# A change to a kernel

A Trainium2 kernel in Tile for eight cores. Each change is traced through the code before it is run; then its result is given, and at the end why.

## The inputs

From the reference program:

~~~python
kernel_name = 'mk_conv_seq_d1_conv_nhwc256_79adce'
def setup_float32(seed: int = 0):
    np.random.seed(seed)
    _w = jnp.asarray
    def _rec_inputs():
        import jax
        import jax.numpy as jnp
        _gk = jax.random.key(0)
        x = -0.0002928 + 1 * jax.random.normal(jax.random.fold_in(_gk, 1), (4, 64, 64, 256), jnp.float32)
        return x
    x = _rec_inputs()
    def _L0_conv_setup():
        import jax, jax.numpy as jnp
        import numpy as np
        key = jax.random.key(0)
        ks = jax.random.split(key, 8)
        B, W, H, C = (4, 64, 64, 256)
        C2 = C // 2
        s = 0.05
        x = jax.random.normal(ks[0], (B, W, H, C), dtype=jnp.float32)
        Wq = jax.random.normal(ks[1], (C, C2), dtype=jnp.float32) * s
        bq = jax.random.normal(ks[2], (C2,), dtype=jnp.float32) * s
        Wk = jax.random.normal(ks[3], (C, C2), dtype=jnp.float32) * s
        bk = jax.random.normal(ks[4], (C2,), dtype=jnp.float32) * s
        Wv = jax.random.normal(ks[5], (C, C), dtype=jnp.float32) * s
        bv = jax.random.normal(ks[6], (C,), dtype=jnp.float32) * s
        gamma = jnp.array([0.5], dtype=jnp.float32)
        return {'x': x, 'Wq': Wq, 'bq': bq, 'Wk': Wk, 'bk': bk, 'Wv': Wv, 'bv': bv, 'gamma': gamma}
    _L0_conv_all = _L0_conv_setup()
    _L0_conv_in = {k: v for k, v in _L0_conv_all.items() if k in ('Wq', 'bq', 'Wk', 'bk', 'Wv', 'bv', 'gamma', )}
    del _L0_conv_all
    return {
        "x": x,
        "L0_conv_Wq": _L0_conv_in["Wq"],
        "L0_conv_bq": _L0_conv_in["bq"],
        "L0_conv_Wk": _L0_conv_in["Wk"],
        "L0_conv_bk": _L0_conv_in["bk"],
        "L0_conv_Wv": _L0_conv_in["Wv"],
        "L0_conv_bv": _L0_conv_in["bv"],
        "L0_conv_gamma": _L0_conv_in["gamma"],
    }
def setup_inputs():
    return {k: jnp.asarray(v).astype(jnp.bfloat16) for k, v in setup_float32(0).items()}
~~~

## The kernel

This version passes the check below.

~~~python
from contextlib import ExitStack
from concourse import bass, masks, mybir
from concourse import replica_groups as RG
from concourse.libnrt import PhysicalAddress
F32 = mybir.dt.float32
I32 = mybir.dt.int32
BF16 = mybir.dt.bfloat16
ACTF = mybir.ActivationFunctionType
ALU = mybir.AluOpType
AX = mybir.AxisListType
ET = mybir.EngineType
CHUNKS = [(0, 512), (512, 512), (1024, 512), (1536, 256), (1792, 256)]
NP = 19
SUMLAG = 2.75
SPREAD = 3
S_MIN = 2.0**-80
S_MAX = 2.0**100
def input_shard_spec():
    return {"x": (("core_a", "core_b"), None, None, None)}
def _peer(arm, r):
    base = arm.logical - arm.logical % 8
    me = RG.logical_to_physical_core_id(arm.logical, arm.node_id_4)
    to = RG.logical_to_physical_core_id(base + r, arm.node_id_4)
    pa = PhysicalAddress.from_phys(to)
    mask = RG.get_dma_mask_from_physical(me, to)
    return dict(pid=pa.pnc, routing_id=arm.pa.rid, dma_engine_mask=mask)
def _n_engines(arm, src, dst):
    base = arm.logical - arm.logical % 8
    a = RG.logical_to_physical_core_id(base + src, arm.node_id_4)
    b = RG.logical_to_physical_core_id(base + dst, arm.node_id_4)
    return bin(RG.get_dma_mask_from_physical(a, b)).count("1")
def kernel(tc, ins, outs):
    nc = tc.nc
    x, out = ins["x"], outs[0]
    xf = x[:, :, :, :].flatten()
    nch = len(CHUNKS)
    h_v = nc.vector.partition_id() % 2
    slot_v = [h_v, 1 - h_v]
    h_a = nc.scalar.partition_id() % 2
    slot_a = [h_a, 1 - h_a]
    with (
        tc.sbuf_pool(name="const", bufs=1) as cp,
        tc.sbuf_pool(name="work", bufs=1) as wp,
        ExitStack() as main,
    ):
        ones = cp.tile([128, 512], BF16, name="ones")
        nc.vector.memset(ones[:], 1.0)
        one1 = cp.tile([1, 1], F32, name="one1")
        nc.vector.memset(one1[:], 1.0)
        ident = cp.tile([128, 128], BF16, name="ident")
        so = cp.tile([128, 2, 16, 128], BF16, name="so")
        xT = cp.tile([128, 2, 8, 2, 128], BF16, name="xT")
        xsrc = xf.rearrange("(c g k j e) -> c g k j e", c=128, g=2, k=2, j=8)
        xr = cp.tile([128, 2, 2, 1024], BF16, name="xr")
        xrsrc = xf.rearrange("(c g a k e) -> c g a k e", c=128, g=2, a=2, k=2)
        wqk = cp.tile([128, 2, 256], BF16, name="wqk")
        wv = cp.tile([128, 2, 256], BF16, name="wv")
        bqk = cp.tile([128, 256], BF16, name="bqk")
        bvt = cp.tile([128, 2], BF16, name="bvt")
        gam = cp.tile([128, 1], BF16, name="gam")
        gbv = cp.tile([128, 2], F32, name="gbv")
        gamf = cp.tile([128, 1], F32, name="gamf")
        tiny = cp.tile([128, 1], F32, name="tiny")
        with tc.high_priority():
            nc.gpsimd.dma_start(out=gam[:], in_=ins["L0_conv_gamma"][:].partition_broadcast(128))
            nc.gpsimd.dma_start(
                out=bvt[:], in_=ins["L0_conv_bv"][:].rearrange("(k p) -> p k", p=128), allow_slow_non_contiguous=True
            )
            masks.make_identity(nc, ident[:])
            nc.gpsimd.memset(tiny[:], 1e-35)
            nc.gpsimd.dma_start(out=bqk[:, 0:128], in_=ins["L0_conv_bq"][:].partition_broadcast(128))
        sh = cp.tile([128, 1], F32, name="sh")
        tl = cp.tile([1, 1], F32, name="tl")
        xn = cp.tile([128, 128], BF16, name="xn")
        for arm in tc.SwitchCoreId([ET.SP], n=128):
            k = arm.logical % 2
            for g in range(2):
                for j0 in range(0, 8, 4):
                    nc.sync.dma_start_transpose(
                        out=xT[:, g, j0 : j0 + 4].rearrange("p j k c -> p (j k) c"),
                        in_=xsrc[:, g, k, j0 : j0 + 4, :].rearrange("c j e -> c (j e)"),
                    )
            nc.sync.dma_start_transpose(out=xn[:], in_=xrsrc[:, 1, 1, k, 896:1024])
        def load_w(dst, name):
            nc.scalar.dma_start(out=dst, in_=ins[name][:, :].rearrange("(k p) d -> p k d", p=128))
        load_w(wqk[:, :, 128:256], "L0_conv_Wk")
        nc.scalar.dma_start(out=bqk[:, 128:256], in_=ins["L0_conv_bk"][:].partition_broadcast(128))
        load_w(wqk[:, :, 0:128], "L0_conv_Wq")
        load_w(wv[:], "L0_conv_Wv")
        nc.scalar.activation(out=tl[:], in_=one1[:], func=ACTF.Exp)
        Q = cp.tile([128, 16, 128], BF16, name="Q")
        Ks = cp.tile([128, 128], BF16, name="Ks")
        Ko, Kr = [cp.tile([128, 2, 8, 128], BF16, name=f"K{o}") for o in "or"]
        Vo, Vr = [cp.tile([128, 2, 4, 2, 256], BF16, name=f"V{o}") for o in "or"]
        wl = CHUNKS[-1][1]
        units = [(ci, 0, 2, 0, CHUNKS[ci][1]) for ci in range(nch - 2)]
        units += [(nch - 2, g, 1, 0, CHUNKS[-2][1]) for g in range(2)]
        units += [(nch - 1, 0, 1, 0, wl), (nch - 1, 1, 1, 0, 128), (nch - 1, 1, 1, 128, 64), (nch - 1, 1, 1, 192, 64)]
        part_w = [u[4] for u in units]
        part_w[-4:-2] = [128, 64]
        tail = len(units) - 5
        n_tail = sum(u[4] // w for u, w in zip(units[tail:], part_w[tail:]))
        recv = [cp.tile([128, 8, gn, cw], BF16, name=f"recv{i}") for i, (_, _, gn, _, cw) in enumerate(units)]
        lim = cp.tile([128, 16], F32, name="lim")
        flag = cp.tile([128, 16], BF16, name="flag")
        fall = cp.tile([128, 8, 16], BF16, name="fall")
        fint = cp.tile([128, 1], I32, name="fint")
        def kt(rho):
            return (Kr if rho // 8 % 2 else Ko)[:, rho // 16, rho % 8, :]
        def vt(rho):
            return (Vr if rho // 16 else Vo)[:, rho // 8 % 2, rho % 8 // 2, rho % 2, :]
        Qf = Q[:].rearrange("c j d -> c (j d)")
        ov = ovs = out[:, :, :, :].rearrange("b w h c -> b (w h c)").rearrange(
            "b (c g a k n) -> c b k g a n", c=128, g=2, a=2, k=2
        )
        with tc.collective(
            replica_groups=[list(range(8))],
            shared_outs=[Kr[:], Vr[:], fall[:]] + [t[:] for t in recv],
            sems=4 + len(units),
        ) as cc, tc.manual_schedule(engines={ET.PE, ET.DVE, ET.Activation}):
            early_t, early_p = ExitStack(), ExitStack()
            tp = early_t.enter_context(tc.psum_pool(name="early_t", bufs=4))
            qp = early_p.enter_context(tc.psum_pool(name="early_p", bufs=4, side="right"))
            def ps_t(shape, dt=F32):
                return tp.tile(shape, dt, name="t", tag="t", bufs=4)
            def ps_p(shape, dt=F32):
                return qp.tile(shape, dt, name="q", tag="q", bufs=4)
            def ps_e(shape, dt=F32):
                return pe.tile(shape, dt, name="e", tag="e", bufs=2)
            def ps_a(shape, dt=F32):
                return pa.tile(shape, dt, name="a", tag="a", bufs=2)
            warm = ps_t([128, 512])
            for i in range(6):
                nc.tensor.matmul(warm[:], lhsT=ones[:, 0:128], rhs=ones[:], start=True, stop=True)
            bb = bqk[:].rearrange("c (a d) -> c a d", a=2)
            def proj(ps, g, js, c0, c1):
                for i, j in enumerate(js):
                    for k in range(2):
                        nc.tensor.matmul(
                            ps[:, i, :],
                            lhsT=xT[:, g, j, k, :],
                            rhs=wqk[:, k, c0:c1],
                            start=k == 0,
                            stop=k == 1,
                        )
            def kput(ps, g, j0, nj):
                nc.vector.tensor_tensor(
                    out=Ko[:, bass.ds(slot_v[g], 1), j0 : j0 + nj, :].rearrange("c o j d -> c (o j) d"),
                    in0=ps,
                    in1=bb[:, 1:2, :].to_broadcast([128, nj, 128]),
                    op=ALU.add,
                )
            def qput(ps, g, q):
                i0 = g * 8 + 4 * q
                nc.vector.tensor_tensor(
                    out=Q[:, i0 : i0 + 4, :], in0=ps, in1=bb[:, 0:1, :].to_broadcast([128, 4, 128]), op=ALU.add
                )
            def qproj(g, q):
                ps = ps_a([128, 4, 128])
                proj(ps, g, range(4 * q, 4 * q + 4), 0, 128)
                qput(ps[:], g, q)
            vput = []
            def vproj(jp, e, dve=False, alloc=ps_a):
                ps = alloc([128, 2, 256])
                for jj in range(2):
                    for k in range(2):
                        nc.tensor.matmul(
                            ps[:, jj, :],
                            lhsT=wv[:, k, e * 128 : (e + 1) * 128],
                            rhs=xT[:, :, 2 * jp + jj, k, :],
                            start=k == 0,
                            stop=k == 1,
                        )
                jl = 2 * jp % 4
                dst = Vo[:, bass.ds((slot_v if dve else slot_a)[jp // 2], 1), jl : jl + 2, e, :].rearrange(
                    "p o j c -> p (o j) c"
                )
                if dve:
                    put = nc.vector.tensor_scalar(
                        out=dst, in0=ps[:], scalar1=gamf[:, 0:1], scalar2=gbv[:, e : e + 1],
                        op0=ALU.mult, op1=ALU.add,
                    )
                    if jp == 1:
                        tc.declare_no_dep(put.ins, vput[-1].ins, reason="the other half of d', whatever the slot")
                else:
                    put = nc.scalar.activation(
                        out=dst, in_=ps[:], func=ACTF.Identity, bias=gbv[:, e : e + 1], scale=gamf[:, 0:1]
                    )
                vput.append(put)
            def send_k():
                for arm in tc.SwitchCoreId([ET.Pool], n=128):
                    r = arm.logical % 8
                    for i in range(2):
                        cc.remote_dma(Kr[:, i], Ko[:, 1 - i], remote_sem=cc.sems[0], **_peer(arm, r ^ 1))
                    cc.wait_inc(cc.sems[0], 2 * _n_engines(arm, r ^ 1, r), acquire=[Kr[:]])
            def send_v():
                for arm in tc.SwitchCoreId([ET.Pool], n=128):
                    r = arm.logical % 8
                    for i in range(2):
                        cc.remote_dma(Vr[:, i], Vo[:, 1 - i], remote_sem=cc.sems[1], **_peer(arm, r ^ 1))
                    for a in range(2):
                        nc.gpsimd.dma_start(out=xr[:, :, a, :], in_=xrsrc[:, :, a, r % 2, :])
                    cc.wait_inc(cc.sems[1], 2 * _n_engines(arm, r ^ 1, r), acquire=[Vr[:]])
            mx = wp.tile([128, 1], BF16, name="mx")
            m1 = wp.tile([1, 1], BF16, name="m1")
            nshift = cp.tile([128, 1], F32, name="nshift")
            def kproj(g, q):
                ps = ps_p([128, 4, 128])
                proj(ps, g, range(4 * q, 4 * q + 4), 128, 256)
                kput(ps[:], g, 4 * q, 4)
                return ps
            nc.scalar.copy(out=gamf[:], in_=gam[:])
            nc.scalar.activation(out=gbv[:], in_=bvt[:], func=ACTF.Copy, scale=gamf[:, 0:1])
            psk = kproj(0, 0)
            psq = ps_p([128, 4, 128])
            proj(psq, 0, range(4), 0, 128)
            nc.vector.tensor_tensor(out=Ks[:], in0=psk[:, 0, :], in1=bb[:, 1, :], op=ALU.add)
            qput(psq[:], 0, 0)
            kproj(0, 1)
            psq = ps_p([128, 4, 128])
            proj(psq, 0, range(4, 8), 0, 128)
            pse = ps_t([128, 256])
            nc.tensor.matmul(pse[:], lhsT=Ks[:], rhs=Qf[:, 0:256], start=True, stop=True)
            nc.vector.reduce_max(out=mx[:], in_=pse[:], axis=AX.X)
            qput(psq[:], 0, 1)
            v00 = ps_t([128, 2, 256])
            psk = ps_p([128, 4, 128])
            proj(psk, 1, range(4), 128, 256)
            kput(psk[:], 1, 0, 4)
            vproj(0, 0, alloc=lambda shape: v00)
            vproj(0, 1, alloc=ps_t)
            psm = ps_t([1, 128], BF16)
            nc.tensor.transpose(out=psm[:], in_=mx[:], identity=ident[:])
            nc.vector.reduce_max(out=m1[:], in_=psm[:], axis=AX.X)
            psk = ps_p([128, 4, 128])
            proj(psk, 1, range(4, 8), 128, 256)
            kput(psk[:], 1, 4, 4)
            send_k()
            psb = ps_t([128, 1])
            vproj(1, 0, alloc=ps_p)
            nc.tensor.matmul(psb[:], lhsT=ones[0:1, 0:128], rhs=m1[:], start=True, stop=True)
            nc.vector.tensor_scalar(out=sh[:], in0=psb[:], scalar1=-2.0, scalar2=80.0, op0=ALU.mult, op1=ALU.add)
            nc.vector.tensor_scalar(out=nshift[:], in0=psb[:], scalar1=-1.0, scalar2=16.0, op0=ALU.mult, op1=ALU.add)
            nc.vector.tensor_tensor(out=nshift[:], in0=nshift[:], in1=sh[:], op=ALU.min)
            vproj(1, 1, True, alloc=ps_p)
            early_t.close()
            pe = main.enter_context(tc.psum_pool(name="pe", bufs=2))
            fill = [
                lambda: None,
                lambda: (vproj(2, 0, True), qproj(1, 0)),
                lambda: vproj(2, 1, True),
                lambda: vproj(3, 0, True),
                lambda: (vproj(3, 1, True), send_v()),
                lambda: qproj(1, 1),
            ]
            steps = []
            for ci, (n0, w) in enumerate(CHUNKS):
                T = 1024 // w
                for t in range(0, 32, T):
                    steps.append((ci, n0, w, T, t))
            P, acc, acs, pair, rinv = {}, {}, {}, {}, {}
            sfin = {}
            todo = []
            def emit_e(i):
                ci, n0, w, T, t = steps[i]
                ps = ps_e([128, T, w])
                for u in range(T):
                    nc.tensor.matmul(ps[:, u, :], lhsT=kt(t + u), rhs=Qf[:, n0 : n0 + w], start=True, stop=True)
                p = wp.tile([128, T, w], BF16, name="p", tag="p", bufs=NP)
                nc.scalar.activation(out=p[:], in_=ps[:], func=ACTF.Exp, bias=nshift[:, 0:1], scale=1.0)
                P[i] = p
                if t // T % 2:
                    todo.append((i + (4 if i < 12 else 0), i))
            def fold(cur, m, w, dt):
                while m > 1:
                    m //= 2
                    nxt = wp.tile([128, m, w], dt, name="part", tag=f"part{m}{dt}", bufs=1)
                    nc.vector.tensor_tensor(out=nxt[:], in0=cur[:, 0:m, :], in1=cur[:, m : 2 * m, :], op=ALU.add)
                    cur = nxt
                return cur
            def emit_adds(i):
                ci, n0, w, T, t = steps[i]
                j = t // T
                p = P[i]
                pr = wp.tile([128, T, w], BF16, name="pr", tag="pr", bufs=2)
                nc.vector.tensor_tensor(out=pr[:], in0=P[i - 1][:], in1=p[:], op=ALU.add)
                if j == 1:
                    pair[ci] = pr
                    return
                if j == 3:
                    acs[ci] = wp.tile([128, T, w], F32, name="acs", tag="acs", bufs=2)
                src = pair[ci] if j == 3 else acs[ci]
                if ci == nch - 1 and t + T >= 32 - 2 * T:
                    if t + T < 32:
                        nc.vector.tensor_tensor(out=acs[ci][:], in0=src[:], in1=pr[:], op=ALU.add)
                        early = fold(acs[ci], T, w, F32)
                        acs[ci] = early
                    else:
                        late = fold(pr, T, w, BF16)
                        sb = wp.tile([128, 1, w], BF16, name="fold", tag="fold1", bufs=2)
                        nc.vector.tensor_tensor(out=sb[:], in0=src[:], in1=late[:], op=ALU.add)
                        sfin[i + 4] = (ci, sb, w)
                    return
                nc.vector.tensor_tensor(out=acs[ci][:], in0=src[:], in1=pr[:], op=ALU.add)
                if t + T == 32:
                    cur, m = acs[ci], T
                    while m > 1:
                        m //= 2
                        nxt = wp.tile([128, m, w], BF16 if m == 1 else F32, name="fold", tag=f"fold{m}", bufs=2)
                        nc.vector.tensor_tensor(out=nxt[:], in0=cur[:, 0:m, :], in1=cur[:, m : 2 * m, :], op=ALU.add)
                        cur = nxt
                    sfin[i + (4 if ci < SPREAD else 3)] = (ci, cur, w)
            def emit_sum(ci, sb, w):
                ps = ps_e([128, 2, 512])
                nb, b0 = w // 128, CHUNKS[ci][0] // 128
                for b in range(nb):
                    nc.tensor.matmul(
                        ps[:, 1, b : b + 1], lhsT=sb[:, 0, b * 128 : (b + 1) * 128], rhs=ones[:, 0:1],
                        start=True, stop=True,
                    )
                sums = lim[:, b0 : b0 + nb]
                if ci < SPREAD or ci == nch - 1:
                    nc.vector.tensor_scalar(out=sums, in0=ps[:, 1, 0:nb], scalar1=1e-35, scalar2=None, op0=ALU.add)
                else:
                    nc.scalar.activation(out=sums, in_=ps[:, 1, 0:nb], func=ACTF.Identity, bias=tiny[:, 0:1])
                col = wp.tile([128, nb], F32, name="col")
                nc.vector.reciprocal(out=col[:], in_=sums)
                if ci < SPREAD:
                    r = wp.tile([128, w], F32, name="rinv", tag="rinv", bufs=2)
                    rinv[ci] = [r[:, b * 128 : (b + 1) * 128] for b in range(nb)], r
                    row = nc.dram_tensor(f"row{ci}", [w], F32)
                    nc.gpsimd.dma_start(
                        out=row[:].rearrange("(b p) -> p b", p=128), in_=col[:], allow_slow_non_contiguous=True
                    )
                    nc.gpsimd.dma_start(out=r[:], in_=row[:].partition_broadcast(128))
                    return
                hl = []
                for b in range(nb):
                    hi = wp.tile([128, 128], BF16, name="hi", tag="hi", bufs=4)
                    nc.vector.tensor_scalar(
                        out=hi[:], in0=ident[:], scalar1=col[:, b : b + 1], scalar2=None, op0=ALU.mult
                    )
                    hl.append(hi)
                for b in range(nb):
                    lo = wp.tile([128, 128], BF16, name="lo", tag="lo", bufs=4)
                    nc.vector.scalar_tensor_tensor(
                        out=lo[:], in0=ident[:], scalar=col[:, b : b + 1], in1=hl[b][:],
                        op0=ALU.mult, op1=ALU.subtract,
                    )
                    hl[b] = hl[b], lo
                spread.append((i + 2, ci, hl))
            seed = [wp.tile([128, 64], BF16, name=f"seed{i}") for i in range(2)]
            def make_seed():
                nc.vector.tensor_scalar(
                    out=seed[0][:], in0=ident[:, 64:128], scalar1=lim[:, 15:16], scalar2=None, op0=ALU.mult
                )
                nc.vector.scalar_tensor_tensor(
                    out=seed[1][:], in0=ident[:, 64:128], scalar=lim[:, 15:16], in1=seed[0][:],
                    op0=ALU.mult, op1=ALU.subtract,
                )
            spread = []
            def emit_spread(bs):
                _, ci, hl = spread[0]
                if bs[0] == 0:
                    spread_ps.append(ps_e([128, 2, 512]))
                    n_r = 1 if len(bs) > 1 else 2
                    rs = [wp.tile([128, 256 // n_r], F32, name="rinv1", tag=f"rinv{n_r}", bufs=n_r) for _ in range(n_r)]
                    rinv[ci] = [rs[b if n_r > 1 else 0][:, 0 if n_r > 1 else b * 128 :][:, 0:128] for b in range(2)], rs[0]
                ps = spread_ps[-1]
                for b in bs:
                    hi, lo = hl[b]
                    nc.tensor.matmul(ps[:, b, 0:128], lhsT=ones[:, 0:128], rhs=hi[:], start=True, stop=False)
                    nc.tensor.matmul(ps[:, b, 0:128], lhsT=ones[:, 0:128], rhs=lo[:], start=False, stop=True)
                if len(bs) > 1:
                    nc.scalar.copy(out=rinv[ci][1][:].rearrange("p (b n) -> p b n", b=2), in_=ps[:, :, 0:128])
                else:
                    nc.scalar.copy(out=rinv[ci][0][bs[0]], in_=ps[:, bs[0], 0:128])
                    ready.append(True)
                if bs[-1] == 1:
                    spread.pop()
            spread_ps = []
            ready, held = [], []
            def make_flag():
                ok = wp.tile([128, 2, 16], F32, name="ok")
                nc.vector.tensor_scalar(out=ok[:, 0, :], in0=lim[:], scalar1=S_MIN, scalar2=None, op0=ALU.is_ge)
                nc.vector.tensor_scalar(out=ok[:, 1, :], in0=lim[:], scalar1=S_MAX, scalar2=None, op0=ALU.is_le)
                okm = wp.tile([128, 1], F32, name="okm")
                nc.vector.tensor_reduce(out=okm[:], in_=ok[:], axis=AX.XY, op=ALU.min)
                nc.vector.tensor_scalar(
                    out=flag[:], in0=okm[:].to_broadcast([128, 16]), scalar1=0.5, scalar2=None, op0=ALU.is_lt
                )
            def send_flag():
                sem = cc.sems[2 + len(units)]
                cc.remote_dma_broadcast_einops(fall[:], flag[:], remote_sem=sem, repeat="R p f -> S p R f")
                cc.wait_inc(sem, 16, acquire=[fall[:]])
            def put_scaled(ui, ps, c0, w):
                ci, g0, gn, u0, _ = units[ui]
                o = wp.tile([128, gn, w], F32, name="o", tag="o", bufs=2)
                blocks, whole = rinv[ci]
                scale = whole if w > 128 else blocks[c0 // 128][:, c0 % 128 :]
                seeded = ui == len(units) - 1
                nc.vector.tensor_tensor(
                    out=recv[ui][:, 0] if seeded else o[:], in0=ps,
                    in1=scale[:, 0:w].unsqueeze(1).to_broadcast([128, gn, w]),
                    op=ALU.mult,
                )
                return None if seeded else o
            def put_sum(ui, o, c0, w):
                ci, g0, gn, u0, _ = units[ui]
                n0 = CHUNKS[ci][0] + c0
                a0, nn = n0 // 1024, n0 % 1024
                eng = nc.gpsimd if ui == tail else nc.vector
                eng.tensor_tensor(
                    out=recv[ui][:, 0, :, c0 - u0 : c0 - u0 + w], in0=o[:],
                    in1=xr[:, g0 : g0 + gn, a0, nn : nn + w], op=ALU.add,
                )
            def finish_part(ui, ps, c0, w):
                scaled = put_scaled(ui, ps, c0, w)
                send_part(ui, scaled, c0, w)
            def send_part(ui, scaled, c0, w):
                ci, g0, gn, u0, uw = units[ui]
                rc = recv[ui]
                n0 = CHUNKS[ci][0] + u0
                a0, nn = n0 // 1024, n0 % 1024
                if scaled is not None:
                    put_sum(ui, scaled, c0, w)
                parts = uw // w
                last = c0 + w == u0 + uw
                final = ci == nch - 1
                for arm in tc.SwitchCoreId([ET.Pool] + [ET.SP] * last + [ET.Activation] * (final and last), n=128):
                    r = arm.logical % 8
                    if r != 0:
                        src, dst = rc[:, 0, :, c0 - u0 : c0 - u0 + w], rc[:, r, :, c0 - u0 : c0 - u0 + w]
                        if ui >= tail:
                            done = cc.sems[3 + len(units)]
                            cc.remote_dma(dst, src, remote_sem=cc.sems[2 + ui], local_sem=done, **_peer(arm, 0))
                            if ui == len(units) - 1:
                                cc.wait_inc(
                                    done, n_tail * _n_engines(arm, r, 0), block_collective=True,
                                    acquire_for_writing=[t[:, 0] for t in recv[tail:]],
                                )
                        else:
                            cc.remote_dma(dst, src, remote_sem=cc.sems[2 + ui], **_peer(arm, 0))
                    elif last:
                        cc.wait_inc(
                            cc.sems[2 + ui],
                            parts * sum(_n_engines(arm, s, 0) for s in range(1, 8)),
                            acquire=[rc[:, 1:8]],
                        )
                        for g in range(gn):
                            for k in range(2):
                                eng = nc.scalar if final and k else nc.sync
                                eng.dma_start(
                                    out=ov[:, :, k, g0 + g, a0, nn : nn + uw],
                                    in_=rc[:, :, g, :].rearrange("c (b k) n -> c b k n", k=2)[:, :, k, :],
                                )
            def finish(*part):
                if units[part[0]][0] == nch - 1 and not ready:
                    held.append(part)
                else:
                    finish_part(*part)
            av = []
            for ui, (ci, g0, gn, c0, cw) in enumerate(units):
                pw = part_w[ui]
                for c in range(c0, c0 + cw, pw):
                    av += [(i, ui, c, pw) for i, s in enumerate(steps) if s[0] == ci]
            def emit_av(a):
                i, ui, c0, cw = av[a]
                ci, g0, gn, u0, uw = units[ui]
                T, t = steps[i][3], steps[i][4]
                seeded = ui == len(units) - 1
                if t == 0:
                    acc[ui] = ps_e([128, 2, 512]) if c0 > u0 else ps_a([128, 2, 512])
                    for k in range(2 * seeded):
                        nc.tensor.matmul(
                            acc[ui][:, 0, 0:cw], lhsT=xn[:], rhs=seed[k][:], start=k == 0, stop=False
                        )
                for u in range(T):
                    for g in range(g0, g0 + gn):
                        nc.tensor.matmul(
                            acc[ui][:, g - g0, 0:cw],
                            lhsT=vt(t + u)[:, g * 128 : (g + 1) * 128],
                            rhs=P[i][:, u, c0 : c0 + cw],
                            start=(t + u == 0 and not seeded),
                            stop=(t + u == 31),
                        )
                if t + T == 32:
                    finish(ui, acc[ui][:, 0:gn, 0:cw], c0, cw)
            n = len(steps)
            a = done = 0
            def advance(to):
                nonlocal a, done
                while a < len(av) and done < to:
                    done += units[av[a][1]][2] * av[a][3] / (2 * CHUNKS[units[av[a][1]][0]][1])
                    emit_av(a)
                    a += 1
            for i in range(n):
                emit_e(i)
                if i in sfin:
                    emit_sum(*sfin.pop(i))
                if i == 1:
                    early_p.close()
                    pa = main.enter_context(tc.psum_pool(name="pa", bufs=2, side="right"))
                if i < len(fill):
                    fill[i]()
                while todo and todo[0][0] <= i:
                    emit_adds(todo.pop(0)[1])
                lag = 5 if i < 12 else 6 if i < 22 else 7 if i < 32 else 8 if i < 42 else 9 if i < 58 else 8.5
                if spread and i >= spread[0][0]:
                    emit_spread([0, 1])
                advance(i + 1 - lag)
            advance(n - 9 + SUMLAG)
            emit_sum(*sfin.popitem()[1])
            make_flag()
            advance(n - 5)
            emit_spread([0])
            for part in held:
                finish_part(*part)
            advance(n - 4.5)
            emit_spread([1])
            make_seed()
            advance(n - 4)
            send_flag()
            advance(n)
            fm = wp.tile([128, 1], BF16, name="fm")
            nc.vector.tensor_reduce(out=fm[:], in_=fall[:], axis=AX.XY, op=ALU.max)
            psf = ps_e([1, 1])
            nc.tensor.matmul(psf[:], lhsT=fm[:], rhs=ones[:, 0:1], start=True, stop=True)
            nc.vector.tensor_scalar(out=fint[0:1, :], in0=psf[:], scalar1=0.5, scalar2=None, op0=ALU.is_gt)
        redo = nc.values_load(
            fint[0:1, 0:1], min_val=0, max_val=1, skip_runtime_bounds_check_because="a comparison's 0 or 1"
        )
        with tc.If(redo > 0):
            every = nc.dram_tensor("every", [8, 128, 2, 2048], BF16)
            xv = xr[:].rearrange("c g a (i d) -> c g (a i) d", d=128)
            with tc.For_i(0, 16, 1) as i:
                qd = wp.tile([128, 128], BF16, name="qd")
                nc.vector.tensor_copy(out=qd[:], in_=Q[:, bass.ds(i, 1), :].rearrange("c o d -> c (o d)"))
                mxs = wp.tile([128, 4], F32, name="mxs")
                sums = wp.tile([128, 4], F32, name="sums")
                nmax = wp.tile([128, 1], F32, name="nmax")
                tot = wp.tile([128, 1], F32, name="tot")
                pn = [wp.tile([128, 1024], BF16, name="p", tag="p", bufs=NP) for _ in range(4)]
                def energies(k):
                    ps = pe.tile([128, 2, 512], F32, name="e", tag="e", bufs=2)
                    for u in range(2):
                        kh = (Kr if k % 2 else Ko)[:, k // 2, 4 * u : 4 * u + 4, :].rearrange("c j d -> c (j d)")
                        nc.tensor.matmul(ps[:, u, :], lhsT=qd[:], rhs=kh, start=True, stop=True)
                    return ps
                for k in range(4):
                    nc.vector.tensor_reduce(out=mxs[:, k : k + 1], in_=energies(k)[:], axis=AX.XY, op=ALU.max)
                nc.vector.tensor_reduce(out=tot[:], in_=mxs[:], axis=AX.X, op=ALU.max)
                nc.vector.tensor_scalar(out=nmax[:], in0=tot[:], scalar1=-1.0, scalar2=None, op0=ALU.mult)
                for k in range(4):
                    nc.scalar.activation(
                        out=pn[k][:], in_=energies(k)[:].rearrange("p u m -> p (u m)"), func=ACTF.Exp,
                        bias=nmax[:, 0:1], scale=1.0, accum_out=sums[:, k : k + 1],
                    )
                rs = wp.tile([128, 1], F32, name="rs")
                nc.vector.tensor_reduce(out=tot[:], in_=sums[:], axis=AX.X, op=ALU.add)
                nc.vector.reciprocal(out=rs[:], in_=tot[:])
                for k in range(4):
                    nc.vector.tensor_scalar(
                        out=pn[k][:], in0=pn[k][:], scalar1=rs[:, 0:1], scalar2=None, op0=ALU.mult
                    )
                av = pa.tile([128, 2, 512], F32, name="a", tag="a", bufs=2)
                for k in range(4):
                    tp = pe.tile([128, 8, 128], BF16, name="e", tag="e", bufs=2)
                    for u in range(8):
                        nc.tensor.transpose(out=tp[:, u, :], in_=pn[k][:, u * 128 : (u + 1) * 128], identity=ident[:])
                    pt = wp.tile([128, 8, 128], BF16, name="p", tag="p", bufs=NP)
                    nc.scalar.copy(out=pt[:], in_=tp[:])
                    for u in range(8):
                        rho = 8 * k + u
                        for g in range(2):
                            nc.tensor.matmul(
                                av[:, g, 0:128],
                                lhsT=vt(rho)[:, g * 128 : (g + 1) * 128],
                                rhs=pt[:, u, :],
                                start=rho == 0,
                                stop=rho == 31,
                            )
                nc.vector.tensor_tensor(
                    out=so[:, :, bass.ds(i, 1), :].rearrange("c g o d -> c g (o d)"),
                    in0=av[:, :, 0:128],
                    in1=xv[:, :, bass.ds(i, 1), :].rearrange("c g o d -> c g (o d)"),
                    op=ALU.add,
                )
            sf = so.rearrange("c g i d -> c g (i d)")
            with tc.collective(replica_groups=[list(range(8))], shared_outs=[every[:]], sems=1) as c2:
                c2.remote_dma_broadcast_einops(
                    every[:], sf, remote_sem=c2.sems[0], repeat="R c g n -> S R c g n"
                )
                c2.wait_inc(c2.sems[0], 16, acquire=[every[:]])
            ea = every[:].rearrange("r c g (a n) -> r c g a n", a=2)
            for r in range(8):
                for g in range(2):
                    nc.gpsimd.dma_start(
                        out=ovs[:, r // 2, r % 2, g, :, :], in_=ea[r, :, g, :, :]
                    )
~~~

## The check

Each version is built for the chip and then run in the instruction-level simulator with its race detector on. The run must end, and the outputs must be finite and agree with the reference within bounds. A version can fail by a data race, a semaphore race, a deadlock, NaN or inf, wrong values, a read of memory that it has not written, or a refusal by the build. The simulator fills memory that was never written with NaN and refuses most reads of bytes that still belong to an earlier tile. Tile gives a tile its slot at its first write; tiles of one tag take their slots in the order in which the code first writes them, while other ready work may be reordered; a deadlock over slots is found when the kernel is built.

## Change 1, to the kernel above

~~~diff
--- before.py
+++ after.py
@@ -95,11 +95,11 @@
         wl = CHUNKS[-1][1]
         units = [(ci, 0, 2, 0, CHUNKS[ci][1]) for ci in range(nch - 2)]
         units += [(nch - 2, g, 1, 0, CHUNKS[-2][1]) for g in range(2)]
-        units += [(nch - 1, 0, 1, 0, wl), (nch - 1, 1, 1, 0, 128), (nch - 1, 1, 1, 128, 64), (nch - 1, 1, 1, 192, 64)]
-        part_w = [u[4] for u in units]
-        part_w[-4:-2] = [128, 64]
-        tail = len(units) - 5
-        n_tail = sum(u[4] // w for u, w in zip(units[tail:], part_w[tail:]))
+        units += [(nch - 1, 0, 1, 0, wl)] + [(nch - 1, 1, 1, c, 64) for c in range(0, wl, 64)]
+        parts = [[u[4]] for u in units]
+        parts[-5] = [128, 64, 64]
+        tail = len(units) - 6
+        n_tail = sum(len(p) for p in parts[tail:])
         recv = [cp.tile([128, 8, gn, cw], BF16, name=f"recv{i}") for i, (_, _, gn, _, cw) in enumerate(units)]
         lim = cp.tile([128, 16], F32, name="lim")
         flag = cp.tile([128, 16], BF16, name="flag")
@@ -424,7 +424,6 @@
                 a0, nn = n0 // 1024, n0 % 1024
                 if scaled is not None:
                     put_sum(ui, scaled, c0, w)
-                parts = uw // w
                 last = c0 + w == u0 + uw
                 final = ci == nch - 1
                 for arm in tc.SwitchCoreId([ET.Pool] + [ET.SP] * last + [ET.Activation] * (final and last), n=128):
@@ -444,7 +443,7 @@
                     elif last:
                         cc.wait_inc(
                             cc.sems[2 + ui],
-                            parts * sum(_n_engines(arm, s, 0) for s in range(1, 8)),
+                            len(parts[ui]) * sum(_n_engines(arm, s, 0) for s in range(1, 8)),
                             acquire=[rc[:, 1:8]],
                         )
                         for g in range(gn):
@@ -461,16 +460,21 @@
                     finish_part(*part)
             av = []
             for ui, (ci, g0, gn, c0, cw) in enumerate(units):
-                pw = part_w[ui]
-                for c in range(c0, c0 + cw, pw):
+                c = c0
+                for pw in parts[ui]:
                     av += [(i, ui, c, pw) for i, s in enumerate(steps) if s[0] == ci]
+                    c += pw
             def emit_av(a):
                 i, ui, c0, cw = av[a]
                 ci, g0, gn, u0, uw = units[ui]
                 T, t = steps[i][3], steps[i][4]
                 seeded = ui == len(units) - 1
+                bank = int(c0 > u0 + parts[ui][0])
                 if t == 0:
-                    acc[ui] = ps_e([128, 2, 512]) if c0 > u0 else ps_a([128, 2, 512])
+                    if c0 == u0:
+                        acc[ui] = ps_a([128, 2, 512])
+                    elif c0 == u0 + parts[ui][0]:
+                        acc[ui] = ps_e([128, 2, 512])
                     for k in range(2 * seeded):
                         nc.tensor.matmul(
                             acc[ui][:, 0, 0:cw], lhsT=xn[:], rhs=seed[k][:], start=k == 0, stop=False
@@ -478,14 +482,14 @@
                 for u in range(T):
                     for g in range(g0, g0 + gn):
                         nc.tensor.matmul(
-                            acc[ui][:, g - g0, 0:cw],
+                            acc[ui][:, g - g0 + bank, 0:cw],
                             lhsT=vt(t + u)[:, g * 128 : (g + 1) * 128],
                             rhs=P[i][:, u, c0 : c0 + cw],
                             start=(t + u == 0 and not seeded),
                             stop=(t + u == 31),
                         )
                 if t + T == 32:
-                    finish(ui, acc[ui][:, 0:gn, 0:cw], c0, cw)
+                    finish(ui, acc[ui][:, bank : bank + gn, 0:cw], c0, cw)
             n = len(steps)
             a = done = 0
             def advance(to):
@@ -518,8 +522,8 @@
                 finish_part(*part)
             advance(n - 4.5)
             emit_spread([1])
+            advance(n - 4)
             make_seed()
-            advance(n - 4)
             send_flag()
             advance(n)
             fm = wp.tile([128, 1], BF16, name="fm")
~~~

### Trace

1. The diff, hunk by hunk.
 - Units and parts: chunk 4's g=1 half becomes four units of 64. `part_w` becomes lists `parts`, with `parts[-5] = [128, 64, 64]`. `tail`, `n_tail`, `recv` and `sems=4 + len(units)` follow.
 - `send_part`: the local `parts` goes, and the wait counts `len(parts[ui])`.
 - `av`: parts are walked with a running `c`.
 - `emit_av`: a new `bank`; the third part of a unit shares the second part's `ps_e` tile, one bank further.
 - The matmul output and the slice given to `finish` gain `bank`.
 - End of schedule: `make_seed()` moves behind `advance(n - 4)`.

2. Units by hand. Units 0-2 are chunks 0-2 (gn 2, 512). Units 3 and 4 are chunk 3 (256). Unit 5 is chunk 4, g=0, 256. Units 6-9 are chunk 4, g=1, at columns 0, 64, 128 and 192. There are 10 units, so `parts[-5]` is unit 5 and `tail` = 10 - 6 = 4, the same unit as before (9 - 5). `n_tail` = 1 + 3 + 4 = 8. Each sender issues one DMA for unit 4, three for unit 5 and one for each of 6-9, which is 8. The local wait on `done` matches.

3. Semaphores. `sems` = 14, indices 0-13. K and V take 0 and 1, units take 2-11, the flag takes 2 + 10 = 12, and `done` takes 3 + 10 = 13. No index is shared. On core 0, unit 5's wait asks for 3 times the engine sum, and each of seven senders issues three DMAs to `cc.sems[7]`. The counts agree.

4. Space. The old g=1 recv tiles held 8*128*2 + 2*(8*64*2) = 4096 bytes per partition; the new four hold 4*1024 = 4096. There is no growth.

5. Does the shared `ps_e` tile mix accumulation groups? For unit 5, c0=0 gives `ps_a`, bank 0. At c0=128, `c0 > u0 + 128` is false, so bank is 0 and a new `ps_e` tile is made. At c0=192, bank is 1, with no new tile. A `[128, 2, 512]` F32 tile has 2 KiB per middle index, so the two parts are in different PSUM banks. The Trainium skill's PSUM page says a `first_mm` clears only the bank that it writes, so part 2's start leaves part 1's sums alone. Closed by the bank index.

6. The shared tile's last reader is part 2's scaling, emitted before `advance(n)`. No wait there depends on a later instruction of the same engine. Tag `a`: unit 4, unit 5 part 0, then units 6, 7, 8 and 9, each waiting for a scaling already emitted.

7. When does each part of unit 5 complete? The `done` increment is gn*pw/(2*chunk width). Chunks 0-2 give 48. Chunk 3 gives 2*8*0.5 = 8, so `done` is 56 at chunk 4's start. Part 0 adds 8*(128/512) = 2, reaching 58. Part 1 adds 8*(64/512) = 1, reaching 59. Part 2 reaches 60, and units 6-9 reach 64. All steps are exact binary fractions.

8. The calls after the loop, n=64. At i=63 the loop reaches 55.5. `advance(n - 9 + SUMLAG)` goes to 57.75, seven of part 0's eight entries. `emit_sum` appends chunk 4 to `spread`. `advance(n - 5)` goes to 59: part 0's eighth entry gives 58, then part 1's eight entries run, the last entered with `done` = 58.875 < 59. So part 1 is finished wholly in this call. Its last entry has t + T = 32 and calls `finish(5, ..., 128, 64)`.

9. Question: is that part held or finished at once? `finish` tests `units[part[0]][0] == nch - 1 and not ready`. `ready` is appended only in the single-block branch of `emit_spread`, and chunk 3 used `emit_spread([0, 1])`, so `ready` is empty. Part 0 and part 1 both go to `held`.

10. What do the held parts read? Next comes `emit_spread([0])`. With `len(bs)` = 1 it sets n_r = 2 and creates two `[128, 128]` tiles of tag `rinv2`. `rinv[4]` becomes blocks rs[0] and rs[1]. It writes only `rinv[ci][0][bs[0]]`, that is rs[0]. Then `for part in held: finish_part(*part)` runs.
 - Part 0: c0=0, w=128, so `blocks[0]`, written.
 - Part 1: c0=128, w=64, so `scale = blocks[c0 // 128][:, c0 % 128 :]` is `blocks[1]`, that is rs[1].

11. Who writes rs[1] before this? The only writer is `nc.scalar.copy(out=rinv[ci][0][bs[0]], ...)` with bs = [1], in `emit_spread([1])`, called after `advance(n - 4.5)`, which itself follows the held loop. Tag `rinv2` appears in no earlier call, because chunk 3 uses `rinv1`, n_r = 1. The tile therefore has no earlier write, and no slot when the `tensor_tensor` of `put_scaled` reads it. Dependencies follow code order, so the later copy cannot serve as this read's producer; it is ordered after the read.

12. Was this order harmless before? Then unit 5's second part was 128 wide, adding 2, and completed at 60, after `emit_spread([1])` at 59.5; only part 0 was in `held`. Splitting it into 64s moved column 128's completion to 59. The order of the spreads was left as it was.

13. Remaining places. Part 2 (c0=192) completes at 60, after `emit_spread([1])`, and reads `blocks[1][:, 64:]`, written. Units 6-9 come later still. `make_seed()` reads `lim[:, 15:16]`, written by the final `emit_sum`, and writes `seed` before unit 9's first matmul at 63. The move closes on that order.

14. Weighing: the counts, PSUM banks, slots and seed hold. One fault is certain on every schedule: unit 5's part at column 128 is scaled by rs[1] before anything has written it. The forecast is a refusal for a read of unwritten memory; a stall of the build over the unallocated tile is the less likely form.

Verdict before the run: it reads memory that it has not written, or goes out of bounds (chance of passing: 3 in 100).

### Result

The version read memory that it had not written, or went out of bounds.

~~~text
concourse.bass_interp.WorkerFailure: Worker process crashed during simulation: 1 (exit code 1), 2 (exit code 1), 3 (exit code 1), 4 (exit code 1), 5 (exit code 1), 6 (exit code 1), 7 (exit code 1), 8 (exit code 1)
Worker 1 raised RuntimeError: Attempt to read data for sbuf tensor rinv1_3782 (id: 184) accessed memory that's uninitialized
(The other workers' errors are in this exception's `raised`, and on stderr.)
~~~

## Trying a fix

Steps 10 and 11 found it: rinv1_3782 is a tile named `rinv1` (tag `rinv2`), rs[1]; Worker 1 reports the read by the held part at column 128. The `emit_spread([1])` copy must precede the held loop; hoisting it there keeps part 0 ahead of part 2.

~~~diff
--- before.py
+++ after.py
@@ -519,8 +519,8 @@
             advance(n - 5)
             emit_spread([0])
+            emit_spread([1])
             for part in held:
                 finish_part(*part)
             advance(n - 4.5)
-            emit_spread([1])
             advance(n - 4)
             make_seed()
~~~

Both `rinv2` tiles are written before either held part reads them. The second spread fills the other bank of the same `ps_e` tile and needs only `hi` and `lo` tiles emitted by `emit_sum`, so tag `e` keeps its order and no count or space total changes. The remaining risk is a fault later in the run that the early crash hid, perhaps in the new units or the seed; the counts recomputed give no sign of one. Chance of passing: 90 in 100.

The patched version passed the check.

The patched version passed in the simulator; it was not run on a chip. The patch cures the fault: `blocks[1]` is written before the held loop. "Worker 1 reports the read by the held part at column 128" is inferred from the code; the message gives neither part nor column. Given up: part 2's four entries between the spreads, so `advance(n - 4.5)` now changes nothing. Finishing only column 128 after `emit_spread([1])` would keep them there.

## Why change 1 failed

The deciding rule is Tile's: in straight code it does not by itself make a read wait for a write that the code emits after it. Before the change, unit 5's second part was 128 wide and finished at 60, after the copy that fills `blocks[1]`, so the held loop never met it.

A chip would be harmed (not run): 64 columns would be multiplied by whatever those SBUF bytes held.

The trace in hindsight. The forecast was right, by the real cause. Steps 8 to 11 decided it; recounted, 57.75, 58, 58.875, 59 and 60 all hold, as do `n_tail` = 8, 14 semaphores and 4096 bytes.

One claim in step 11 is that the tile has "no slot when the `tensor_tensor` of `put_scaled` reads it": it holds for the order in which slots are given, at the first write. The run got as far as simulation and named an sbuf tensor, so the tile had an address by then. The step's finding, no earlier write, stands.

This also settles step 14's open doubt, "a stall of the build over the unallocated tile": the build completed. That doubt was a guess about the builder. The patched version passed, so the check found no second fault behind this one.

To carry over. When a unit of work is split into smaller parts, recompute at which call each part now completes, and check that the scale block picked by its column is written before any deferred-work loop that may now hold more than one part.
